# A change to a kernel

A Trainium2 kernel in Tile for eight cores. Each change is traced through the code before it is run; then its result is given, and at the end why.

## The inputs

From the reference program:

~~~python
kernel_name = 'mk_prb_d1_jaxref_r8_8176f8'
~~~

The reference program's inputs, by name, type and shape, before any split over the cores:

~~~text
L0_attn_h: bfloat16 [4, 512, 128]
L0_attn_Wq: bfloat16 [128, 1024]
L0_attn_Wk: bfloat16 [128, 1024]
L0_attn_Wv: bfloat16 [128, 1024]
L0_attn_Wo: bfloat16 [1024, 128]
L0_attn_gamma: bfloat16 [128]
L0_attn_beta: bfloat16 [128]
L0_ffn_router_w: bfloat16 [8, 128]
L0_ffn_gate_w: bfloat16 [8, 128, 256]
L0_ffn_gate_b: bfloat16 [8, 256]
L0_ffn_up_w: bfloat16 [8, 128, 256]
L0_ffn_up_b: bfloat16 [8, 256]
L0_ffn_down_w: bfloat16 [8, 256, 128]
L0_ffn_down_b: bfloat16 [8, 128]
~~~

## The kernel

This version passes the check below.

~~~python
import math
from concourse import bass, mybir
from concourse.libnrt import (
    PhysicalAddress,
    get_dma_mask_from_physical,
    logical_to_physical_core_id,
)
FP32 = mybir.dt.float32
BF16 = mybir.dt.bfloat16
U32 = mybir.dt.uint32
ACT = mybir.ActivationFunctionType
OP = mybir.AluOpType
AX = mybir.AxisListType
CORES = 8
P = 128
D = 128
NH = 8
DH = 64
TOK = 512
NE = 8
LN_EPS = 1e-5
WARM = 8
SUM_MAX = 2.0**60
SUM_MIN = 2.0**-60
L = D - 1
EVAC = (3, 5, 6, 7)
MANUAL = {mybir.EngineType.PE, mybir.EngineType.DVE, mybir.EngineType.Activation}
SCALE = 1.0 / math.sqrt(DH)
def input_shard_spec():
    return {
        "L0_attn_h": (("core_a", "core_b"), None, None),
    }
def _peer(arm, rank):
    logical = arm.logical - arm.logical % CORES + rank
    phys = logical_to_physical_core_id(logical, arm.node_id_4, trn_type="TRN2")
    return PhysicalAddress.from_phys(phys), get_dma_mask_from_physical(arm.pa.phys, phys)
def kernel(tc, ins, outs):
    from contextlib import ExitStack
    nc = tc.nc
    h = ins["L0_attn_h"]
    out = outs[0]
    groups = [list(range(CORES))]
    with ExitStack() as ctx:
        cp = ctx.enter_context(tc.sbuf_pool(name="const", bufs=1))
        fp = ctx.enter_context(tc.sbuf_pool(name="fall", bufs=2))
        wp = ctx.enter_context(tc.sbuf_pool(name="work", bufs=NE))
        dp = ctx.enter_context(tc.tile_pool(name="dram", bufs=1, space=bass.MemoryType.DRAM))
        sm = ctx.enter_context(tc.psum_pool(name="sm", bufs=2))
        scores_pool = ExitStack()
        big = scores_pool.enter_context(tc.psum_pool(name="big", bufs=3))
        x = cp.tile([P, 4, D], BF16, name="x")
        nc.sync.dma_start(
            out=x[:].rearrange("p (f n) d -> p f (n d)", n=2),
            in_=h[0, :, :].rearrange("(f p n) d -> p f (n d)", f=2, n=2),
        )
        wk = cp.tile([P, 512], BF16, name="wk")
        wq = cp.tile([P, 512], BF16, name="wq")
        wv = cp.tile([P, 512], BF16, name="wv")
        wo = cp.tile([P, 4, D], BF16, name="wo")
        hs = nc.sync.partition_id() % 2
        nc.sync.dma_start(out=wk[:], in_=ins["L0_attn_Wk"][:, bass.ds(hs * 512, 512)])
        nc.sync.dma_start(out=wq[:], in_=ins["L0_attn_Wq"][:, bass.ds(hs * 512, 512)])
        nc.sync.dma_start(out=wv[:], in_=ins["L0_attn_Wv"][:, bass.ds(hs * 512, 512)])
        rw = cp.tile([NE, D], BF16, name="rw")
        nc.sync.dma_start(out=rw[:], in_=ins["L0_ffn_router_w"][:, :])
        gw = cp.tile([P, NE, 256], BF16, name="gw")
        uw = cp.tile([P, NE, 256], BF16, name="uw")
        dw = cp.tile([P, NE, 2, D], BF16, name="dw")
        db = cp.tile([P, D], BF16, name="db")
        gam = cp.tile([P, D], BF16, name="gam")
        nc.sync.dma_start(out=wo[:], in_=ins["L0_attn_Wo"][bass.ds(hs * 512, 512), :].rearrange("(c p) d -> p c d", p=P))
        last = cp.tile([P, 2, NE, 256], BF16, name="last")
        for k, (w, n) in enumerate(((gw, "gate"), (uw, "up"))):
            nc.sync.dma_start(out=w[0:L, :, :], in_=ins[f"L0_ffn_{n}_w"][:, 0:L, :].rearrange("e d f -> d e f"))
            nc.sync.dma_start(out=w[L:D, :, :], in_=ins[f"L0_ffn_{n}_b"][:, :].unsqueeze(0))
        for k, n in enumerate(("gate", "up")):
            row = ins[f"L0_ffn_{n}_w"][:, L : L + 1, :].rearrange("e o f -> o e f")
            nc.sync.dma_start(out=last[0:L, k, :, :], in_=row.to_broadcast([L, NE, 256]))
        nc.sync.dma_start(out=dw[:], in_=ins["L0_ffn_down_w"].rearrange("e (p c) d -> p e c d", c=2))
        nc.sync.dma_start(out=gam[:], in_=ins["L0_attn_gamma"][:].partition_broadcast(P))
        nc.scalar.preload_act_table_set("natural_log_exp_and_others")
        with tc.manual_schedule(engines={mybir.EngineType.DVE}):
            ident = cp.tile([P, P], BF16, name="ident")
            nc.vector.memset(ident[:], 0.0)
            ones = cp.tile([P, TOK], BF16, name="ones")
            nc.vector.memset(ones[:], 1.0)
            eps = cp.tile([P, 1], FP32, name="eps")
            nc.vector.memset(eps[:], LN_EPS)
            mhalf = cp.tile([P, 2], FP32, name="mhalf")
            nc.vector.memset(mhalf[:], -0.5)
            hv = nc.vector.partition_id() % 2
        identf = cp.tile([P, P], FP32, name="identf")
        nc.gpsimd.affine_select(
            out=ident[:], in_=ident[:], compare_op=OP.not_equal, fill=1.0, base=0,
            pattern=[[-1, P]], channel_multiplier=1,
        )
        nc.gpsimd.memset(db[:], 0.0)
        nc.sync.dma_start(out=db[32:33, :], in_=ins["L0_attn_beta"][:].unsqueeze(0))
        xb = cp.tile([P, 256], BF16, name="xb")
        nc.sync.dma_start(out=xb[L:D, :], in_=ones[0:1, 0:256])
        nc.sync.dma_start(out=db[0:NE, :], in_=ins["L0_ffn_down_b"][:, :])
        hp = nc.gpsimd.partition_id() % 2
        vaug = cp.tile([P, 4, NH, DH + 1], BF16, name="vaug")
        iota = cp.tile([P, 2, NE], FP32, name="iota")
        recv = cp.tile([P, CORES, 2 * D], BF16, name="recv")
        prcv = cp.tile([P, 2 * D + 2], BF16, name="prcv")
        warm = big.tile([P, 2, TOK], FP32, name="big")
        for _ in range(WARM):
            nc.tensor.matmul(warm[:, 0, :], lhsT=ones[:, 0:P], rhs=ones[:], start=True, stop=True)
        xf = x[:].rearrange("p t d -> p (t d)")
        def tile_of(t):
            first = hv * 256 if t < 2 else 256 - hv * 256
            return xf[:, bass.ds(first + (t % 2) * D, D)]
        st = cp.tile([P, 4, 6], FP32, name="st")
        mv = cp.tile([P, 4, 3], FP32, name="mv")
        xn = cp.tile([P, 4, D], BF16, name="xn")
        xnT = cp.tile([P, TOK], BF16, name="xnT")
        rwT = cp.tile([P, NE], BF16, name="rwT")
        xT = cp.tile([P, 256], BF16, name="xT")
        xo = cp.tile([P, 2, D], BF16, name="xo")
        raw = cp.tile([P, 3, NE], FP32, name="raw")
        hident = cp.tile([P, P], BF16, name="hident")
        qT = cp.tile([P, 4, TOK], BF16, name="qT")
        kT = cp.tile([P, 4, TOK], BF16, name="kT")
        nc.gpsimd.tensor_copy(xo[:], x[:, bass.ds(hp * 2, 2), :])
        with tc.manual_schedule(engines=MANUAL):
            for hf in range(2):
                ts = slice(2 * hf, 2 * hf + 2)
                for t in (2 * hf, 2 * hf + 1):
                    nc.vector.bn_stats(st[:, t, :], tile_of(t))
                for t in (2 * hf, 2 * hf + 1):
                    nc.vector.bn_aggr(mv[:, t, 0:2], st[:, t, :])
                nc.scalar.activation(mv[:, ts, 2], mv[:, ts, 1], ACT.Ln, bias=eps[:, 0:1])
                nc.scalar.activation(mv[:, ts, 2], mv[:, ts, 2], ACT.Exp, scale=-0.5)
            for t in range(4):
                nc.vector.tensor_scalar(
                    xn[:, t, :], tile_of(t), mv[:, t, 0:1], mv[:, t, 2:3], OP.subtract, OP.mult
                )
            for hf in range(2):
                pt = sm.tile([P, 256], BF16, name="sm")
                for k, t in enumerate((2 * hf, 2 * hf + 1)):
                    nc.tensor.transpose(pt[:, k * P : (k + 1) * P], xn[:, t, :], ident[:])
                if hf == 0:
                    nc.scalar.copy(xnT[:, hf * 256 : (hf + 1) * 256], pt[:])
                else:
                    nc.vector.tensor_copy(xnT[:, hf * 256 : (hf + 1) * 256], pt[:])
            for i, (w, dst, hf) in enumerate(((wk, kT, 0), (wq, qT, 0), (wq, qT, 1), (wk, kT, 1))):
                cols = slice(hf * 256, hf * 256 + 256)
                quarter = big.tile([P, 2, TOK], FP32, name="big")[:, 0, 0:256] if i in (0, 1, 2) else sm.tile([P, 256], FP32, name="sm")[:]
                nc.tensor.matmul(quarter, lhsT=w[:, 0:P], rhs=xnT[:, cols], start=True, stop=True)
                if i == 0:
                    nc.scalar.copy(dst[:, 0, cols], quarter)
                else:
                    nc.vector.tensor_copy(dst[:, 0, cols], quarter)
                if i == 1:
                    prt = warm[:, 1, :].bitcast(BF16)[:, 0 : 256 + NE]
                    nc.tensor.transpose(prt[:, 256 : 256 + NE], rw[:], ident[0:NE, 0:NE])
                    for t in range(2):
                        nc.tensor.transpose(prt[:, t * P : (t + 1) * P], xo[:, t, :], ident[:])
                    nc.vector.tensor_copy(rwT[:], prt[:, 256 : 256 + NE])
                    nc.vector.tensor_copy(xT[:], prt[:, 0:256])
        mvo = mv[:, 0:2, :]
        xnTo = xnT[:, 0:256]
        nc.gpsimd.tensor_copy(identf[:], ident[:])
        nc.gpsimd.memset(vaug[:, :, :, DH : DH + 1], 1.0)
        for e in range(NE):
            nc.gpsimd.memset(iota[:, :, e], float(e))
        nc.gpsimd.tensor_scalar(hident[:], ident[:], 0.5, None, OP.mult)
        nc.gpsimd.memset(recv[:].bitcast(FP32), 0.0)
        lg = cp.tile([P, 2, NE], FP32, name="lg")
        top = cp.tile([P, 2, 8], FP32, name="top")
        idx = cp.tile([P, 2, 8], U32, name="idx")
        idxf = cp.tile([P, 2, 2], FP32, name="idxf")
        ex = cp.tile([P, 2, NE], FP32, name="ex")
        zs = cp.tile([P, 2], FP32, name="zs")
        m0 = cp.tile([P, 2, NE], FP32, name="m0")
        m1 = cp.tile([P, 2, NE], FP32, name="m1")
        pe = cp.tile([P, 2, NE], FP32, name="pe")
        ss = cp.tile([P, 2], FP32, name="ss")
        peT = cp.tile([P, 256], BF16, name="peT")
        nc.gpsimd.memset(peT[:], 0.0)
        nc.gpsimd.memset(peT[32:33, :], 1.0)
        pdr = dp.tile([NE, 256], BF16, name="pdr")
        pbc = cp.tile([P, NE, 256], BF16, name="pbc")
        xnp = cp.tile([P, NE, 256], BF16, name="xnp")
        def bc(ap):
            return ap.unsqueeze(2).to_broadcast([P, 2, NE])
        def router_logits():
            pl = warm[:, 0, 0 : 3 * NE].rearrange("p (n e) -> p n e", n=3)
            nc.tensor.matmul(pl[:, 2, :], lhsT=ones[:, 0:P], rhs=rwT[:], start=True, stop=True)
            for t in range(2):
                nc.tensor.matmul(
                    pl[:, t, :], lhsT=xT[:, t * P : (t + 1) * P], rhs=rwT[:], start=True, stop=True
                )
            nc.vector.tensor_copy(raw[:], pl)
        def router_top():
            nc.gpsimd.tensor_tensor(m0[:], raw[:, 2:3, :].to_broadcast([P, 2, NE]), bc(mvo[:, :, 0]), OP.mult)
            nc.gpsimd.tensor_tensor(lg[:], raw[:, 0:2, :], m0[:], OP.subtract)
            for t in range(2):
                nc.vector.max(top[:, t, :], lg[:, t, :])
            for t in range(2):
                nc.vector.max_index(idx[:, t, :], top[:, t, :], lg[:, t, :])
        def router_mask():
            nc.vector.tensor_copy(idxf[:], idx[:, :, 0:2])
            nc.vector.tensor_tensor(m0[:], iota[:], idxf[:, :, 0:1].to_broadcast([P, 2, NE]), OP.is_equal)
            nc.vector.tensor_tensor(m1[:], iota[:], idxf[:, :, 1:2].to_broadcast([P, 2, NE]), OP.is_equal)
            nc.gpsimd.tensor_tensor(lg[:], lg[:], bc(top[:, :, 0]), OP.subtract)
            nc.gpsimd.tensor_tensor(lg[:], lg[:], bc(mvo[:, :, 2]), OP.mult)
            nc.gpsimd.tensor_tensor(m0[:], m0[:], m1[:], OP.add)
        def router_exp():
            nc.scalar.activation(ex[:], lg[:], ACT.Exp)
        def router_probs():
            nc.gpsimd.tensor_tensor(pe[:], ex[:], m0[:], OP.mult)
            nc.vector.reduce_sum(zs[:], ex[:], axis=AX.X)
            nc.vector.reduce_sum(ss[:], pe[:], axis=AX.X)
        def router_scale():
            nc.vector.scalar_tensor_tensor(ss[:], zs[:], 1e-9, ss[:], OP.mult, OP.add)
            nc.vector.reciprocal(ss[:], ss[:])
            nc.gpsimd.tensor_tensor(pe[:], pe[:], bc(ss[:]), OP.mult)
        def router_spread():
            ppt = sm.tile([NE, 256], FP32, name="sm")
            for t in range(2):
                nc.tensor.transpose(ppt[:, t * P : (t + 1) * P], pe[:, t, :], identf[:])
            nc.vector.tensor_copy(peT[0:NE, :], ppt[:])
            nc.sync.dma_start(out=pdr[:], in_=peT[0:NE, :])
            for q in range(2):
                es = slice(q * 4, q * 4 + 4)
                nc.sync.dma_start(
                    out=pbc[:, es, :].rearrange("p e t -> p (e t)"),
                    in_=pdr[es, :].rearrange("e t -> (e t)").partition_broadcast(P),
                )
            nc.gpsimd.tensor_copy(xb[0:L, :], xnT[0:L, 0:256])
            for e in range(NE):
                nc.gpsimd.tensor_tensor(uw[0:L, e, :], uw[0:L, e, :], last[0:L, 1, e, :], OP.subtract)
            for e in range(NE):
                nc.gpsimd.tensor_tensor(xnp[:, e, :], xb[:], pbc[:, e, :], OP.mult)
        at = cp.tile([P, 4, NH * DH], BF16, name="at")
        atT = cp.tile([P, 4, TOK], BF16, name="atT")
        rinv = cp.tile([P, NH, 4], FP32, name="rinv")
        pts = [cp.tile([P, 4, 2, TOK], BF16, name=f"pt{c}") for c in range(4)]
        def scores_half(hf):
            ps = big.tile([P, 2, 2, 256], FP32, name="big")
            cols = slice(hf * 256, hf * 256 + 256)
            for jc in range(2):
                for k in range(2):
                    r = slice(k * DH, (k + 1) * DH)
                    nc.tensor.matmul(
                        ps[:, k, jc, :], lhsT=kT[r, 0, jc * P : (jc + 1) * P], rhs=qT[r, 0, cols],
                        start=True, stop=True,
                    )
            nc.scalar.activation(
                pts[0][:, 0:2, :, cols].rearrange("p j k i -> p k j i"), ps[:], ACT.Exp, scale=SCALE
            )
        def project(w, dst, c):
            pq = sm.tile([P, TOK], FP32, name="sm")
            nc.tensor.matmul(pq[:], lhsT=w[:, c * P : (c + 1) * P], rhs=xnT[:], start=True, stop=True)
            nc.vector.tensor_copy(dst[:, c, :], pq[:])
        def vproj(t):
            pv = sm.tile([P, TOK], FP32, name="sm")
            nc.tensor.matmul(pv[:], lhsT=xnT[:, t * P : (t + 1) * P], rhs=wv[:], start=True, stop=True)
            nc.vector.tensor_copy(vaug[:, t, :, 0:DH], pv[:].rearrange("p (n d) -> p n d", n=NH))
        def scores(c, jc):
            ps = big.tile([P, 2, TOK], FP32, name="big")
            for k in range(2):
                r = slice(k * DH, (k + 1) * DH)
                nc.tensor.matmul(
                    ps[:, k, :], lhsT=kT[r, c, jc * P : (jc + 1) * P], rhs=qT[r, c, :],
                    start=True, stop=True,
                )
            nc.scalar.activation(pts[c][:, jc, :, :], ps[:], ACT.Exp, scale=SCALE)
        pos = {}
        def pvmul(n, jcs=range(4)):
            c, k = divmod(n, 2)
            if 0 in jcs:
                pos[n] = sm.tile([P, 4, DH + 1], FP32, name="sm")
            po = pos[n]
            for jc in jcs:
                for it in range(4):
                    nc.tensor.matmul(
                        po[:, it, :], lhsT=pts[c][:, jc, k, it * P : (it + 1) * P], rhs=vaug[:, jc, n, :],
                        start=jc == 0 and it == 0, stop=jc == 3 and it == 3,
                    )
            if 3 in jcs:
                nc.vector.reciprocal(rinv[:, n, :], po[:, :, DH])
                nc.vector.tensor_mul(
                    at[:, :, n * DH : (n + 1) * DH], po[:, :, 0:DH],
                    rinv[:, n, :].unsqueeze(2).to_broadcast([P, 4, DH]),
                )
        def turn(c, pa=None):
            if pa is None:
                pa = sm.tile([P, TOK], BF16, name="sm")[:] if c == 0 else bank.tile([P, TOK], BF16, name="bank")[:]
            for it in range(4):
                nc.tensor.transpose(pa[:, it * P : (it + 1) * P], at[:, it, c * P : (c + 1) * P], ident[:])
            nc.vector.tensor_copy(atT[:, c, :], pa)
        hT = cp.tile([P, NE, 2, 256], BF16, name="hT")
        sgs, pus = {}, {}
        def gate_weights(q):
            es = slice(2 * q, 2 * q + 2)
            nc.vector.tensor_tensor(gw[0:L, es, :], gw[0:L, es, :], last[0:L, 0, es, :], OP.subtract)
        def gate(e):
            pg = bank.tile([P, 2, 256], FP32, name="bank")
            for c in range(2):
                nc.tensor.matmul(pg[:, c, :], lhsT=gw[:, e, c::2], rhs=xb[:], start=True, stop=True)
            sg = wp.tile([P, 2, 256], BF16, name="sg")
            nc.scalar.activation(sg[:], pg[:], ACT.Silu)
            sgs[e] = sg
        def first_gates():
            pg = big.tile([P, 2, TOK], FP32, name="big")
            for e in range(2):
                for c in range(2):
                    nc.tensor.matmul(
                        pg[:, e, c * 256 : (c + 1) * 256], lhsT=gw[:, e, c::2], rhs=xb[:], start=True, stop=True
                    )
            sg = wp.tile([P, 2, 2, 256], BF16, name="sg2")
            nc.scalar.activation(sg[:].rearrange("p e c t -> p e (c t)"), pg[:], ACT.Silu)
            for e in range(2):
                sgs[e] = sg[:, e, :, :]
        def up(e):
            pu = bank.tile([P, 2, 256], FP32, name="bank")
            for c in range(2):
                nc.tensor.matmul(pu[:, c, :], lhsT=uw[:, e, c::2], rhs=xnp[:, e, :], start=True, stop=True)
            pus[e] = pu
        def evac(e):
            su = wp.tile([P, 2, 256], BF16, name="su")
            nc.scalar.copy(su[:], pus[e][:])
            pus[e] = su
        def hidden(e, toks=slice(0, 256)):
            nc.vector.tensor_mul(hT[:, e, :, toks], pus[e][:, :, toks], sgs[e][:, :, toks])
        def down(e, ts=range(2)):
            for t in ts:
                for c in range(2):
                    nc.tensor.matmul(
                        pd[t], lhsT=hT[:, e, c, t * P : (t + 1) * P], rhs=dw[:, e, c, :],
                        start=False, stop=(e == NE - 1 and c == 1),
                    )
        good = cp.tile([P, 2], BF16, name="good")
        ext = cp.tile([P, 2], FP32, name="ext")
        flag = cp.tile([1, 1], U32, name="flag")
        def check_sums():
            sums = rinv[:].rearrange("p n t -> p (n t)")
            nc.vector.tensor_reduce(ext[:, 0:1], sums, axis=AX.X, op=OP.max)
            nc.vector.tensor_reduce(ext[:, 1:2], sums, axis=AX.X, op=OP.min)
            nc.vector.tensor_scalar(ext[:, 0:1], ext[:, 0:1], 1.0 / SUM_MIN, None, OP.is_le)
            nc.vector.scalar_tensor_tensor(
                good[:], ext[:, 1:2].to_broadcast([P, 2]), 1.0 / SUM_MAX, ext[:, 0:1].to_broadcast([P, 2]),
                OP.is_ge, OP.mult,
            )
        def count_sums():
            pc = bank.tile([P, 2], FP32, name="bank")
            nc.tensor.matmul(pc[:], lhsT=ones[:, 0:P], rhs=good[:], start=True, stop=True)
            nc.vector.tensor_copy(psend[:, 2 * D : 2 * D + 2], pc[:])
        psend = cp.tile([P, 2 * D + 2], BF16, name="psend")
        y = cp.tile([P, 2, D], FP32, name="y")
        with tc.manual_schedule(engines=MANUAL | {mybir.EngineType.Pool}):
            scores_half(0)
            router_logits()
            project(wk, kT, 1)
            scores_half(1)
            project(wq, qT, 1)
            scores(0, 2)
            vproj(0)
            router_top()
            scores(0, 3)
            vproj(1)
            router_mask()
            scores(1, 0)
            router_exp()
            project(wk, kT, 2)
            scores(1, 1)
            project(wq, qT, 2)
            scores(1, 2)
            vproj(2)
            vproj(3)
            router_probs()
            scores(1, 3)
            scores(2, 0)
            router_scale()
            pvmul(0)
            project(wk, kT, 3)
            scores(2, 1)
            router_spread()
            scores(2, 2)
            project(wq, qT, 3)
            pvmul(1)
            gate_weights(0)
            scores(2, 3)
            scores(3, 0)
            pvmul(2)
            gate_weights(1)
            pvmul(3)
            gate_weights(2)
            scores(3, 1)
            scores(3, 2)
            turn(0)
            gate_weights(3)
            scores(3, 3)
            nc.scalar.preload_act_table_set("silu_and_others")
            pvmul(4)
            first_gates()
            pvmul(5)
            scores_pool.close()
            bank = ctx.enter_context(tc.psum_pool(name="bank", bufs=6, reuse_waits="tile"))
            for _ in range(0):
                nc.tensor.matmul(bank.tile([P, 2], FP32, name="bank")[0:1, :], lhsT=ones[:, 0:1], rhs=good[:], start=True, stop=True)
            turn(1)
            pvmul(6, range(3))
            pvmul(7, range(3))
            pvmul(6, range(3, 4))
            pvmul(7, range(3, 4))
            turn(2)
            up(0)
            gate(2)
            check_sums()
            gate(3)
            turn(3)
            pw = sm.tile([P, 4, D], FP32, name="sm")
            for it in range(4):
                nc.tensor.matmul(
                    pw[:, it, :], lhsT=xnT[:, it * P : (it + 1) * P], rhs=hident[:], start=it == 0, stop=False
                )
            for c in range(4):
                if c == 2:
                    gate(4)
                if c == 3:
                    hidden(0)
                    count_sums()
                for it in range(4):
                    nc.tensor.matmul(
                        pw[:, it, :], lhsT=atT[:, c, it * P : (it + 1) * P], rhs=wo[:, c, :],
                        start=False, stop=(c == 3 and it == 3),
                    )
            nc.scalar.copy(psend[:, 0 : 2 * D], pw[:, 2:4, :].rearrange("p n d -> p (n d)"))
            up(1)
            gate(5)
            hidden(1)
        res = cp.tile([P, 2, D], BF16, name="res")
        st2 = cp.tile([P, 2, 6], FP32, name="st2")
        mv2 = cp.tile([P, 2, 2], FP32, name="mv2")
        rs2 = cp.tile([P, 2], FP32, name="rs2")
        w1 = cp.tile([P, 2, D], FP32, name="w1")
        def norm_stats():
            nc.vector.tensor_add(
                y[:], pw[:, 0:2, :], prcv[:, 0 : 2 * D].rearrange("p (n d) -> p n d", n=2)
            )
            nc.vector.tensor_tensor(flag[:], psend[0:1, 2 * D : 2 * D + 1], prcv[0:1, 2 * D : 2 * D + 1], OP.add)
            row_stats()
        def row_stats():
            for t in range(2):
                nc.vector.bn_stats(st2[:, t, :], y[:, t, :])
            for t in range(2):
                nc.vector.bn_aggr(mv2[:, t, :], st2[:, t, :])
            nc.gpsimd.tensor_scalar(rs2[:], mv2[:, :, 1], LN_EPS, None, OP.add)
            nc.gpsimd.tensor_tensor(rs2[:], rs2[:], mhalf[:], OP.pow)
        def norm_apply():
            for t in range(2):
                nc.vector.scalar_tensor_tensor(w1[:, t, :], y[:, t, :], mv2[:, t, 0:1], gam[:], OP.subtract, OP.mult)
        def attention_with_max():
            nc.gpsimd.tensor_copy(y[:], xn[:, 0:2, :])
            with tc.For_i(0, 8 * P, P, hint_engines=()) as c:
                cs = bass.ds(c, P)
                fw = fp.tile([P, 4, P], BF16, name="fw")
                for i, w in enumerate(("L0_attn_Wk", "L0_attn_Wq", "L0_attn_Wv")):
                    nc.sync.dma_start(out=fw[:, i, :], in_=ins[w][:, cs])
                nc.sync.dma_start(out=fw[:, 3, :], in_=ins["L0_attn_Wo"][cs, :])
                fk = fp.tile([P, TOK], BF16, name="fk")
                fq = fp.tile([P, 256], BF16, name="fq")
                fv = fp.tile([P, 4, P], BF16, name="fv")
                fa = fp.tile([P, 2, P], BF16, name="fa")
                pb = bank.tile([P, TOK], FP32, name="bank")
                pk, pq, ps, po = pb[:], pb[:, 0:256], pb[:], pb[:, 0:P]
                pv = pb[:].rearrange("p (t d) -> p t d", t=4)
                pt = pb[:].bitcast(BF16)[:, 0:TOK].rearrange("p (t d) -> p t d", t=4)
                nc.tensor.matmul(pk, lhsT=fw[:, 0, :], rhs=xnT[:], start=True, stop=True)
                nc.vector.tensor_copy(fk[:], pk)
                nc.tensor.matmul(pq, lhsT=fw[:, 1, :], rhs=xnTo, start=True, stop=True)
                nc.vector.tensor_copy(fq[:], pq)
                for t in range(4):
                    nc.tensor.matmul(
                        pv[:, t, :], lhsT=xnT[:, t * P : (t + 1) * P], rhs=fw[:, 2, :], start=True, stop=True
                    )
                nc.vector.tensor_copy(fv[:], pv)
                for k in range(2):
                    r = slice(k * DH, (k + 1) * DH)
                    for t in range(2):
                        nc.tensor.matmul(
                            ps, lhsT=fq[r, t * P : (t + 1) * P], rhs=fk[r, :], start=True, stop=True
                        )
                        fm = fp.tile([P, 3], FP32, name="fm")
                        nc.vector.tensor_reduce(fm[:, 0:1], ps, axis=AX.X, op=OP.max)
                        nc.vector.tensor_scalar(fm[:, 1:2], fm[:, 0:1], -SCALE, None, OP.mult)
                        fe = fp.tile([P, TOK], BF16, name="fe")
                        nc.scalar.activation(
                            fe[:], ps, ACT.Exp, bias=fm[:, 1:2], scale=SCALE, accum_out=fm[:, 2:3]
                        )
                        nc.vector.reciprocal(fm[:, 2:3], fm[:, 2:3])
                        for j in range(4):
                            nc.tensor.transpose(pt[:, j, :], fe[:, j * P : (j + 1) * P], ident[:])
                        ft = fp.tile([P, 4, P], BF16, name="ft")
                        nc.vector.tensor_copy(ft[:], pt)
                        for j in range(4):
                            nc.tensor.matmul(po[:, 0:DH], lhsT=ft[:, j, :], rhs=fv[:, j, r], start=j == 0, stop=j == 3)
                        nc.vector.tensor_scalar(fa[:, t, r], po[:, 0:DH], fm[:, 2:3], None, OP.mult)
                for t in range(2):
                    nc.tensor.transpose(pt[:, 0, :], fa[:, t, :], ident[:])
                    ft = fp.tile([P, P], BF16, name="ft")
                    nc.vector.tensor_copy(ft[:], pt[:, 0, :])
                    nc.tensor.matmul(po, lhsT=ft[:], rhs=fw[:, 3, :], start=True, stop=True)
                    nc.vector.tensor_add(y[:, t, :], y[:, t, :], po)
            row_stats()
            norm_apply()
        with tc.collective(replica_groups=groups, shared_outs=[prcv[:], recv[:]], sems=3) as cc:
            s_pair, s_near, s_far = cc.sems
            for arm in tc.SwitchCoreId([mybir.EngineType.Pool], n=512):
                rank = arm.logical % CORES
                pa_, mask = _peer(arm, rank ^ 1)
                cc.remote_dma(
                    prcv[:], psend[:], remote_sem=s_pair, pid=pa_.pnc, routing_id=pa_.rid, dma_engine_mask=mask
                )
            cc.wait_inc(s_pair, 16, acquire=[prcv[:]])
            pd = [sm.tile([P, D], FP32, name="sm")[:], bank.tile([P, D], FP32, name="bank")[:]]
            with tc.manual_schedule(engines=MANUAL):
                for t in range(2):
                    nc.tensor.matmul(pd[t], lhsT=ident[:], rhs=xo[:, t, :], start=True, stop=False)
                    nc.tensor.matmul(pd[t], lhsT=peT[:, t * P : (t + 1) * P], rhs=db[:], start=False, stop=False)
                up(2)
                gate(6)
                up(3)
                evac(3)
                gate(7)
                down(0)
                hidden(2)
                down(1)
                norm_stats()
                up(4)
                up(5)
                evac(5)
                hidden(3)
                down(2)
                up(6)
                evac(6)
                hidden(4)
                norm_apply()
                up(7)
                evac(7)
                down(3)
                down(4)
                hidden(5)
                hidden(6)
                down(5)
                safe = nc.values_load(flag[0:1, 0:1], min_val=0, max_val=2 * P)
                down(6)
                for t in range(2):
                    hidden(7, slice(t * P, t * P + P))
                    down(7, (t,))
                with tc.If(safe < 2 * P, preferred_fallthrough_block=False):
                    attention_with_max()
                for t in range(2):
                    nc.vector.scalar_tensor_tensor(res[:, t, :], w1[:, t, :], rs2[:, t : t + 1], pd[t], OP.mult, OP.add)
            for arm in tc.SwitchCoreId([mybir.EngineType.Pool], n=512):
                rank = arm.logical % CORES
                if rank == 0:
                    cc.wait_inc(s_near, 16 * 3, acquire=[recv[:, 1:4, :]])
                    cc.wait_inc(s_far, 8 * 4, acquire=[recv[:, 4:8, :]])
                else:
                    pa_, mask = _peer(arm, 0)
                    cc.remote_dma(
                        recv[:, rank, :], res[:].rearrange("p n d -> p (n d)"), remote_sem=s_near if rank < 4 else s_far,
                        pid=pa_.pnc, routing_id=pa_.rid, dma_engine_mask=mask,
                    )
        rows = out[:, :, :].flatten_outer_dims().rearrange("(r p n) d -> p r (n d)", p=P, n=2)
        nc.scalar.dma_start(out=rows[:, 0, :], in_=res[:].rearrange("p n d -> p (n d)"))
        nc.sync.dma_start(out=rows[:, 1:4, :], in_=recv[:, 1:4, :])
        nc.scalar.dma_start(out=rows[:, 4:8, :], in_=recv[:, 4:8, :])
~~~

## The check

Each version is built for the chip and then run in the instruction-level simulator with its race detector on. The run must end, and the outputs must be finite and agree with the reference within bounds. A version can fail by a data race, a semaphore race, a deadlock, NaN or inf, wrong values, a read of memory that it has not written, or a refusal by the build. The simulator fills memory that was never written with NaN and refuses most reads of bytes that still belong to an earlier tile. Tile gives a tile its slot at its first write; tiles of one tag take their slots in the order in which the code first writes them, while other ready work may be reordered; a deadlock over slots is found when the kernel is built. The race detector takes semaphore waits and drains, with what follows from them, as order. Queue order serves between TensorE's matmuls and transposes, except in the row-tile case below; on another engine it does not order a compute instruction's write after an earlier compute instruction's read, whatever the distance. It also counts as data races, when nothing orders them, two engines on one PSUM bank and 32-partition quadrant, reads included; two matmuls from different row tiles of one tiling mode into one bank and quadrant; and two Pool instructions in which different Q7 cores both read or both write the same 16 partitions, the cores being counted from each operand's start partition. A wait on an engine's compute instruction covers its earlier compute instructions. Most reads of SBUF or PSUM bytes last written under another tensor's name are refused, padding included.

## Change 1, to the kernel above

~~~diff
--- before.py
+++ after.py
@@ -146,7 +146,7 @@
                     nc.vector.tensor_copy(xnT[:, hf * 256 : (hf + 1) * 256], pt[:])
             for i, (w, dst, hf) in enumerate(((wk, kT, 0), (wq, qT, 0), (wq, qT, 1), (wk, kT, 1))):
                 cols = slice(hf * 256, hf * 256 + 256)
-                quarter = big.tile([P, 2, TOK], FP32, name="big")[:, 0, 0:256] if i in (0, 1, 2) else sm.tile([P, 256], FP32, name="sm")[:]
+                quarter = big.tile([P, 2, TOK], FP32, name="big")[:, 0, 0:256] if i < 2 else sm.tile([P, 256], FP32, name="sm")[:]
                 nc.tensor.matmul(quarter, lhsT=w[:, 0:P], rhs=xnT[:, cols], start=True, stop=True)
                 if i == 0:
                     nc.scalar.copy(dst[:, 0, cols], quarter)
@@ -400,8 +400,6 @@
             pvmul(5)
             scores_pool.close()
             bank = ctx.enter_context(tc.psum_pool(name="bank", bufs=6, reuse_waits="tile"))
-            for _ in range(0):
-                nc.tensor.matmul(bank.tile([P, 2], FP32, name="bank")[0:1, :], lhsT=ones[:, 0:1], rhs=good[:], start=True, stop=True)
             turn(1)
             pvmul(6, range(3))
             pvmul(7, range(3))
~~~

### Trace

1. The diff, hunk by hunk.
- Hunk 1: `if i in (0, 1, 2)` becomes `if i < 2`. The i=2 projection quarter (wq, hf=1, into `qT[:, 0, 256:512]`) leaves tag `big` (2 banks per slot, 3 slots) for tag `sm` (1 bank per slot, 2 slots). Its shape there is [P,256] FP32, 1 KiB.
- Hunk 2: deletes `for _ in range(0)` and its matmul on a `bank` tile.

2. Hunk 2. `range(0)` has no trips, so neither `bank.tile` nor the matmul was ever created. No semaphore, slot or accumulation group goes away with it. `good` keeps its writer in `check_sums` and its reader in `count_sums`. No effect.

3. PSUM space. `big` is 3 × 2 = 6 banks and `sm` is 2, so 8 in all. The largest `sm` tile stays 2 KiB (`[P, TOK] FP32`), so the tag does not grow. The new matmul output is 256 fp32 in one bank, which is legal.

4. `sm` slots by hand: pt(hf=0) S0, pt(hf=1) S1, i=2 S0, i=3 S1, `project(wk, kT, 1)` S0. Can i=2 overwrite pt0 while it is still read? pt0's reader is `nc.scalar.copy(xnT[:, 0:256], pt[:])`, and the i=0 matmul already needs its result, so TensorE has that wait before i=2. The i=3 quarter takes S1 after the DVE copy of pt1, which i=2 needs too through `xnT[:, 256:512]`. Neither wait points forward in any queue.

5. Bank conflict on S0: ACT reads pt0, then TensorE writes i=2 after that read, then DVE reads it by `nc.vector.tensor_copy(dst[:, 0, cols], quarter)` after the write. The next writer, `project`, waits for that DVE copy. The three engines form a chain. The copy names exactly the 256 columns the matmul wrote, so no padding or old pt0 bytes are read.

6. `big` slots. Before: warm B0, i=0 B1, i=1 B2, i=2 B1, `scores_half(0)` B2, `scores_half(1)` B1, `scores(0,2)` B0. After: warm B0, i=0 B1, i=1 B2, `scores_half(0)` B1, `scores_half(1)` B2, `scores(0,2)` B0. Does any tile need warm's slot before warm is released? Warm ends with `nc.vector.tensor_copy(raw[:], pl)` in `router_logits()`, which stands before `scores_half(1)`. `scores(0,2)` comes later still, so no cycle.

7. `scores_half(0)` on B1 waits for the ACT copy of i=0, which also produces the kT it reads. `scores_half(1)` on B2 waits for the DVE copy of i=1, and its data needs `qT[:, 0, 256:512]` from i=2's DVE copy, later on that queue. Both are behind it in program order.

8. Row tiles: k=0 reads partitions 0–63 and k=1 reads 64–127, with `ps[:, k, ...]` 2 KiB apart, hence separate banks. Swapping B1 with B2 keeps both halves bank-aligned. Earlier full-row matmuls there are drained through their copies.

9. Late rotation. From `scores_half(0)` to `first_gates` there are 2+2+4+4+4+1 = 17 `big` tiles, cycling B1, B2, B0. Index 14 (`scores(3,2)`) is B0, 15 (`scores(3,3)`) B1, 16 (`first_gates`) B2. Before, the last two were exchanged. `bank` then lays six slots on these banks: turn(1) b0, turn(2) b1, up(0) b2, gate(2) b3, gate(3) b4, turn(3) b5. If slots are handed out in that order, up(0) and gate(2) wait for the Exp of `scores(3,3)`, and gate(3) and turn(3) for the Silu of `first_gates`. All of these are ACT instructions already issued, and none depends on a `bank` tile. Any other assignment would meet the same three predecessors, so there is no deadlock.

10. `sm` parity shifts for every later tile. Does an accumulation group share a bank? `pvmul(6, range(3))` and `pvmul(7, range(3))` hold the two slots together; `turn(2)` uses `bank`, so no third `sm` tile is wanted until `pw`. Each group opens with `start` on its own bank: `jc == 0 and it == 0`, `it == 0` for pw, the ident matmul for pd[0]. The Trainium skill's PSUM page says such a `first_mm` clears the bits of the whole bank in the written quadrants, so leftover bits from i=2 do not matter.

11. Values: the operands, `start=True` and the bf16 destination of i=2 are unchanged; only its address moves. Remote sends, their semaphores and SBUF are untouched.

12. Weighing: no fault was met. The riskiest new access is the i=2 matmul into pt0's bank, closed by the ACT copy to `xnT[:, 0:256]` that TensorE must already have awaited for i=0. The forecast is that the version passes.

Verdict before the run: it passes the check (chance of passing: 96 in 100).

### Result

The version passed the check.

## Why change 1 passed

A near version read memory that it had not written, or went out of bounds:

~~~text
concourse.bass_interp.WorkerFailure: Worker process crashed during simulation: 1 (exit code 1), 2 (exit code 1), 3 (exit code 1), 4 (exit code 1), 5 (exit code 1), 6 (exit code 1), 7 (exit code 1), 8 (exit code 1)
Worker 1 raised RuntimeError: Attempt to read data for sbuf tensor good_269 (id: 60) accessed memory that's uninitialized
(The other workers' errors are in this exception's `raised`, and on stderr.)
~~~

From that version to this one:

~~~diff
--- before.py
+++ after.py
@@ -147,5 +147,5 @@
             for i, (w, dst, hf) in enumerate(((wk, kT, 0), (wq, qT, 0), (wq, qT, 1), (wk, kT, 1))):
                 cols = slice(hf * 256, hf * 256 + 256)
-                quarter = big.tile([P, 2, TOK], FP32, name="big")[:, 0, 0:256] if i in (0, 1, 2) else sm.tile([P, 256], FP32, name="sm")[:]
+                quarter = big.tile([P, 2, TOK], FP32, name="big")[:, 0, 0:256] if i < 2 else sm.tile([P, 256], FP32, name="sm")[:]
                 nc.tensor.matmul(quarter, lhsT=w[:, 0:P], rhs=xnT[:, cols], start=True, stop=True)
                 if i == 0:
@@ -401,6 +401,4 @@
             scores_pool.close()
             bank = ctx.enter_context(tc.psum_pool(name="bank", bufs=6, reuse_waits="tile"))
-            for _ in range(2):
-                nc.tensor.matmul(bank.tile([P, 2], FP32, name="bank")[0:1, :], lhsT=ones[:, 0:1], rhs=good[:], start=True, stop=True)
             turn(1)
             pvmul(6, range(3))
~~~

The place where this could most easily break is the read of `good` on TensorE. `check_sums()` writes all of `good[:]`, after `gate(2)`. The only remaining reader is the matmul in `count_sums()`, called at `c == 3` of the output projection, after that write.

The near version ran `for _ in range(2):` with `rhs=good[:]` right after the `bank` pool opened, before `turn(1)` and so before `check_sums()`. Its message, "sbuf tensor good_269 ... uninitialized", names that tensor. Those matmuls are its only reads of `good` ahead of the writer. The deciding rule comes from the check and the message: a matmul may not read memory never written. In the kernel before change 1 the loop was `range(0)`, so deleting it removes nothing that ran.

The live edit moves the i=2 quarter to `sm`. With the two slots taken in turn it follows the first `pt`; in the other slot it would follow the second, whose DVE copy produces the `xnT[:, 256:512]` that its matmul reads. `nc.scalar.copy(xnT[:, hf * 256 : (hf + 1) * 256], pt[:])` reads that tile and feeds the i=0 matmul, which is earlier in TensorE program order. The quarter is then fully written over its 256 columns and drained by `nc.vector.tensor_copy(dst[:, 0, cols], quarter)`.

On a chip. No chip run of this version is shown, and a pass in the simulator leaves that open.

The trace in hindsight. The forecast was right. Step 2 decides the `good` question: no trip, writer and reader kept. Steps 4 and 5 close the live edit. 

Recounted: 6 + 2 banks; 2+2+4+4+4+1 = 17 `big` tiles; index 15 is `scores(3,3)` and 16 is `first_gates`.

Steps 4 to 9 rest on a guessed slot choice, since the allocator is not printed. Strict rotation would hand `scores_half(0)` warm's slot, although `router_logits()` still writes warm afterwards. The pass settles that no such deadlock arises, and that the shifted `sm` order builds. The exact banks are not shown by the run. Step 2 did not say that a nonzero trip count would read `good` before `check_sums()`.

To carry over. When an edit removes or adds a warm-up matmul loop, evaluate its trip count and compare each operand's first write with the loop's place. When a tile changes PSUM tag, follow the previous holder of its new slot to its last reader.
